# A change to a kernel

A Trainium2 kernel in Tile for eight cores. Each change is traced through the code before it is run; then its result is given, and at the end why.

## The inputs

From the reference program:

~~~python
kernel_name = 'mk_seq_preln_d2_jaxref_r8_64d589'
~~~

The reference program's inputs, by name, type and shape, before any split over the cores:

~~~text
L0_attn_x: bfloat16 [4, 1024, 128]
L0_attn_q_heads: bfloat16 [128, 128]
L0_attn_k_heads: bfloat16 [128, 128]
L0_attn_v_heads: bfloat16 [128, 128]
L0_attn_output_proj: bfloat16 [128, 128]
L0_ffn_Wfc_s: bfloat16 [128, 512]
L0_ffn_bfc_s: bfloat16 [512]
L0_ffn_Wproj_s: bfloat16 [512, 128]
L0_ffn_bproj_s: bfloat16 [128]
L0_ffn_Wr: bfloat16 [128, 8]
L0_ffn_Wfc: bfloat16 [8, 128, 512]
L0_ffn_bfc: bfloat16 [8, 512]
L0_ffn_Wproj: bfloat16 [8, 512, 128]
L0_ffn_bproj: bfloat16 [8, 128]
L1_attn_Wq: bfloat16 [128, 16, 64]
L1_attn_Wkv_down: bfloat16 [128, 32]
L1_attn_Wk_up: bfloat16 [32, 16, 64]
L1_attn_Wv_up: bfloat16 [32, 16, 64]
L1_attn_Wout: bfloat16 [16, 64, 128]
L1_ffn_gate_w: bfloat16 [16, 128]
L1_ffn_expert_bias: bfloat16 [16]
L1_ffn_w_gate: bfloat16 [16, 128, 128]
L1_ffn_w_up: bfloat16 [16, 128, 128]
L1_ffn_w_down: bfloat16 [16, 128, 128]
L1_ffn_shared_gate_w: bfloat16 [128, 128]
L1_ffn_shared_up_w: bfloat16 [128, 128]
L1_ffn_shared_down_w: bfloat16 [128, 128]
~~~

## The kernel

This version passes the check below. Parts that the changes do not touch are left out, as marked.

~~~python
import math
import ml_dtypes
import numpy as np
import concourse.bass as bass
import concourse.tile as tile
from concourse import mybir
from concourse.libnrt import PhysicalAddress
from concourse.replica_groups import get_dma_mask_from_physical, logical_to_physical_core_id
BF = mybir.dt.bfloat16
F32 = mybir.dt.float32
AF = mybir.ActivationFunctionType
OP = mybir.AluOpType
# ... lines 13 to 24 left out
def _consts():
    ident = np.eye(128)
# ... lines 27 to 35 left out
    blob = np.concatenate([ident, e.reshape(128, -1), bsel.reshape(128, -1), row0], 1)
# ... lines 37 to 48 left out
def kernel(tc, ins, outs):
# ... lines 50 to 56 left out
    thr_d = nc.inline_tensor(np.ascontiguousarray(pos.reshape(8, 128, 1)), name="c_thr")
    key_d = nc.inline_tensor(np.ascontiguousarray(pos.reshape(1, 1024)), name="c_key")
    rmh_d = nc.inline_tensor(np.repeat(np.eye(16, dtype=np.float32), 8, 0), name="c_rmh")
    scratch = [nc.dram_tensor(n, sh, dt) for n, sh, dt in (
# ... lines 61 to 65 left out
    with (
        tc.sbuf_pool(name="const", bufs=1) as cp,
        tc.tile_pool(name="pS", bufs=2, space=PSUM) as pS,
        tc.tile_pool(name="pY", bufs=1, space=PSUM) as pY,
        tc.tile_pool(name="pM", bufs=2, space=PSUM) as pM,
        nc.allow_low_precision(reason="bf16 matmul operands"),
    ):
        work_pool = tc.sbuf_pool(name="work", bufs=1)
        wp = work_pool.__enter__()
# ... lines 75 to 84 left out
        ident = cp.tile([128, 128], BF, name="ident")[:]
# ... lines 86 to 94 left out
        nc.scalar.dma_start(out=ident, in_=blob_d[:, 0:128])
# ... lines 96 to 154 left out
        def layernorm(xin, T, xn, tag):
# ... lines 156 to 161 left out
                nc.vector.bn_aggr(out=mv[:, t, :], in_=st[:, t, :])
            nc.vector.tensor_scalar(out=ve[:], in0=mv[:, :, 1], scalar1=1e-5, scalar2=None, op0=OP.add)
            nc.gpsimd.tensor_tensor(out=rs[:], in0=ve[:], in1=mhalf[:, 0:T], op=OP.pow)
            for t in range(T):
                nc.vector.tensor_scalar(out=xn[:, t, :], in0=xin[:, t, :], scalar1=mv[:, t, 0:1],
                                        scalar2=rs[:, t:t + 1], op0=OP.subtract, op1=OP.mult)
        def misc(shape, dt=F32):
            return pM.tile(shape, dt, name="misc", tag="misc")
        wqu = cp.tile([128, 128], BF, name="wqu")
# ... lines 171 to 177 stand in the diff
        qv0 = cp.tile([128, 2, 4, 512], BF, name="qv0")
        def ln0(hf):
            js = slice(4 * hf, 4 * hf + 4)
            T = 4
            xin, xn = xall[:, js, :], xn0[:, js, :]
            st = wp.tile([128, T, 6], F32, name=f"sta{hf}")
            mv = wp.tile([128, T, 2], F32, name=f"mva{hf}")
            ve = wp.tile([128, T], F32, name=f"vea{hf}")
# ... lines 186 to 193 left out
            nc.vector.tensor_scalar(out=ve[:], in0=mv[:, :, 1], scalar1=1e-5, scalar2=None, op0=OP.add)
            nc.gpsimd.tensor_tensor(out=rs[:], in0=ve[:], in1=mhalf[:, 0:T], op=OP.pow)
            yield
            for t in range(T):
                nc.vector.tensor_scalar(out=xn[:, t, :], in0=xin[:, t, :], scalar1=mv[:, t, 0:1],
                                        scalar2=rs[:, t:t + 1], op0=OP.subtract, op1=OP.mult)
            yield
        def p0_t(hf):
            tp = misc([128, 4, 128], BF)
            for j in range(4):
                nc.tensor.transpose(tp[:, j, :], xn0[:, 4 * hf + j, :], ident)
# ... lines 205 to 210 left out
        def p0_q(hf, mm, v, qp=None, cp_=None):
            qp = misc([128, 512])[:] if qp is None else qp
            for k in range(2):
                nc.tensor.matmul(qp[:, 256 * k:256 * k + 256].rearrange("p (j c) -> p j c", j=4), lhsT=wqm[:, v, 2 * mm + k, :],
                                 rhs=xn0T[:, 4 * hf:4 * hf + 4, 0:64], start=(k == 0), stop=(k == 1), skip_group_check=True)
            (cp_ or nc.vector.tensor_copy)(out=qv0[:, v, 2 * mm:2 * mm + 2, 256 * hf:256 * hf + 256],
                                           in_=qp.rearrange("p (k c) -> p k c", k=2))
        def p0_v(hf):
            vp = misc([128, 4, 128])
            for j in range(4):
                nc.tensor.matmul(vp[:, j, :], lhsT=xn0T[:, 4 * hf + j, :], rhs=wkv0[:, 1, :], start=(j == 0), stop=(j == 3),
                                 skip_group_check=True)
            nc.vector.tensor_copy(out=v0[:, 4 * hf:4 * hf + 4, :], in_=vp[:])
        def wom_build():
            wTp = misc([128, 128], BF)
            nc.tensor.transpose(wTp[:], w4[:, 3, :], ident)
            nc.vector.tensor_copy(out=woT[:], in_=wTp[:])
            for m in range(4):
                nc.vector.tensor_scalar(out=wom[:, m, :], in0=woT[:], scalar1=rm[:, m:m + 1], scalar2=None, op0=OP.mult)
        l1 = ln0(1)
        with tc.manual_schedule(engines={mybir.EngineType.PE, mybir.EngineType.DVE}):
# ... lines 232 to 239 left out
            for i in range(2):
                nc.tensor.transpose(wTp[:, i, :], w4[:, i, :], ident)
# ... lines 242 to 253 left out
            p0_k(0, pY.tile([128, 512], F32, name="kp", tag="SS")[:], nc.scalar.copy)
            p0_q(0, 0, 0, pS.tile([128, 512], F32, name="sp", tag="S")[:])
            p0_q(0, 0, 1, pS.tile([128, 512], F32, name="sp", tag="S")[:], nc.scalar.copy)
            wTp = misc([128, 2, 128], BF)
            nc.tensor.transpose(wTp[:, 0, :], w4[:, 2, :], ident)
# ... lines 259 to 262 left out
        x2 = [wp.tile([128, 2, 128], F32, name=f"x2_{q}") for q in range(2)]
        xn1T = [wp.tile([128, 256], BF, name=f"xn1T_{q}") for q in range(2)]
        gate0 = [wp.tile([128, 2, 8], F32, name=f"gate0_{q}") for q in range(2)]
        gT = [wp.tile([128, 2, 128], BF, name=f"gT_{q}") for q in range(2)]
        xn2T = [wp.tile([128, 256], BF, name=f"xn2T_{q}") for q in range(2)]
        qv1 = cp.tile([128, 2, 4, 512], BF, name="qv1")
        Lt = cp.tile([128, 8, 2, 64], BF, name="Lt")
        Ln = cp.tile([128, 8, 32], BF, name="Ln")
        Lt2 = Lt[:].rearrange("p j s c -> p j (s c)")
# ... lines 272 to 282 stand in the diff
        wvo = cp.tile([128, 4, 128], BF, name="wvo")
        wkv4 = cp.tile([128, 4, 32], BF, name="wkv4")
        gwT = cp.tile([128, 16], F32, name="gwT")
        wgT, wuT, wdT = [cp.tile([128, 17, 128], BF, name=f"wT{i}") for i in range(3)]
        def late():
            for q in range(2):
                nc.gpsimd.memset(gpad[q][:], 0.0)
                nc.gpsimd.memset(gpad[q][:, :, 0:1], 1.0)
            nc.vector.tensor_copy(out=identf[:], in_=ident)
# ... lines 292 to 297 left out
        def prep_a():
            nc.vector.tensor_copy(out=wrf[:], in_=wr[:])
            tp = misc([128, 8, 128], BF)
            for a in range(8):
                nc.tensor.transpose(tp[:, a, :], wq1[:, 128 * a:128 * a + 128], ident)
            nc.vector.tensor_copy(out=wqT[:], in_=tp[:])
        def prep_b():
            tp = misc([128, 2, 8, 32], BF)
            for i, w in enumerate((wku, wvu)):
                for a in range(8):
                    nc.tensor.transpose(tp[:, i, a, :], w[:, 128 * a:128 * a + 128], ident[0:32, 0:32])
            nc.vector.tensor_copy(out=wkuT[:], in_=tp[:])
        def prep_c(b):
            f = misc([128, 8, 32])
            for a in range(8):
                nc.tensor.matmul(f[:, a, :], lhsT=wqT[64 * b:64 * b + 64, a, :], rhs=wkuT[64 * b:64 * b + 64, 0, a, :],
                                 start=(a == 0), stop=(a == 7), skip_group_check=True)
            nc.vector.tensor_copy(out=wf1[:, b].rearrange("d (a b) c -> d a b c", b=2)[:, :, b, :], in_=f[:])
        def prep_d(b):
            f = misc([128, 4, 128])
            for a in range(8):
                h = 2 * a + b
                g, r = h // 4, h % 4
                nc.tensor.matmul(f[32 * r:32 * r + 32, g, :], lhsT=wkuT[64 * b:64 * b + 64, 1, a, :], rhs=wou[64 * b:64 * b + 64, a, :],
                                 start=(g == 0), stop=(g == 3), skip_group_check=True, tile_position=(64 * b, 32 * r))
            for r in (b, b + 2):
                nc.vector.tensor_copy(out=wvo[32 * r:32 * r + 32], in_=f[32 * r:32 * r + 32])
        def prep_e():
            nc.vector.tensor_copy(out=wkv4[:], in_=wkv[:].unsqueeze(1).to_broadcast([128, 4, 32]))
            tp = misc([128, 16], BF)
            nc.tensor.transpose(tp[:], gw[:], ident[0:16, 0:16])
            nc.vector.tensor_copy(out=gwT[:], in_=tp[:])
        def prep_f(tl, o, a, n):
            tp = misc([128, 8, 128], BF)
            for k in range(n):
                nc.tensor.transpose(tp[:, k, :], tl[:, a + k, :], ident)
# ... lines 334 to 338 left out
        def norm(st, s, SSr, ysb, yn):
            hi, lo = SSr
            R = misc([128, 2, 256])
            for gl in range(2):
                for k, rr in enumerate((hi, lo)):
                    nc.tensor.matmul(R[:, gl, :], lhsT=BSEL[:, 2 * s + gl, :], rhs=rr[:], start=(gl == 0 and k == 0),
                                     stop=(k == 1), skip_group_check=True)
            nc.vector.tensor_tensor(out=yn[:, 2 * s:2 * s + 2, :], in0=ysb[s][:], in1=R[:], op=OP.mult)
        def oproj(yn, wo, xres, xout):
            op_ = misc([128, 2, 128])
            for t in range(2):
                for g in range(4):
                    nc.tensor.matmul(op_[:, t, :], lhsT=yn[:, g, t:256:2], rhs=wo[:, g, :], start=(t == 0 and g == 0),
                                     stop=(g == 3), skip_group_check=True)
            nc.vector.tensor_tensor(out=xout[:], in0=op_[:], in1=xres, op=OP.add)
        def rec_of(SS, qt):
            src = SS
            if qt == 0:
                src = wp.tile([128, 256], F32, name="ssb", tag="ssb", bufs=2)
                nc.vector.tensor_copy(out=src[:], in_=SS[:])
            rec = wp.tile([128, 256], F32, name="rec", tag="rec", bufs=2)
            nc.vector.reciprocal(out=rec[:], in_=src[:])
            hi = wp.tile([128, 256], BF, name="rhi", tag="rhi", bufs=2)
            nc.vector.tensor_copy(out=hi[:], in_=rec[:])
            lo = wp.tile([128, 256], BF, name="rlo", tag="rlo", bufs=2)
            nc.vector.tensor_tensor(out=lo[:], in0=rec[:], in1=hi[:], op=OP.subtract)
            return hi, lo
        def post(L, qt, SSr, ysb):
# ... lines 367 to 375 left out
            def c3():
# ... lines 377 to 381 left out
                else:
                    (nc.scalar.copy if qt else nc.vector.tensor_copy)(out=xn3T[qt][:].rearrange("d (t p) -> d t p", t=2), in_=tp[:])
                st["xf"] = wp.tile([128, 2, 128], F32, name="xf", tag="xf", bufs=2)
                nc.vector.tensor_copy(out=st["xf"][:], in_=tp[:])
            def c4():
                ne = (8, 16)[L]
                lp = misc([128, 2, ne])
                for t in range(2):
                    nc.tensor.matmul(lp[:, t, :], lhsT=st["xf"][:, t, :], rhs=(wrf, gwT)[L][:], start=(t == 0), stop=(t == 1),
                                     skip_group_check=True)
                (router0, router1)[L](qt, lp)
            def c5():
                if L == 0:
                    tp = misc([128, 2, 128], BF)
                    for t in range(2):
                        nc.tensor.transpose(tp[:, t, :], gpad[qt][:, t, :], ident)
                    nc.vector.tensor_copy(out=gT[qt][:], in_=tp[:])
                else:
                    tp = misc([16, 2, 128], BF)
                    for t in range(2):
                        nc.tensor.transpose(tp[:, t, :], gp1[qt][:, t, :], ident)
                    nc.vector.tensor_copy(out=gT1[qt][:].rearrange("e (t p) -> e t p", t=2), in_=tp[:])
            return [c0, c1, c2, c3, c4, c5]
        def router0(qt, lp):
            lg = wp.tile([128, 2, 8], F32, name="lg", tag="lg", bufs=2)
            nc.vector.tensor_copy(out=lg[:], in_=lp[:])
            m8 = wp.tile([128, 2, 8], F32, name="m8", tag="m8", bufs=2)
            for t in range(2):
                nc.vector.max(out=m8[:, t, :], in_=lg[:, t, :])
            df = wp.tile([128, 2, 4], F32, name="df", tag="df", bufs=2)
            nc.vector.tensor_tensor(out=df[:, :, 0:1], in0=m8[:, :, 0:1], in1=m8[:, :, 1:2], op=OP.subtract)
            nc.scalar.activation(df[:, :, 1:2], df[:, :, 0:1], AF.Tanh, scale=0.5)
            nc.vector.tensor_scalar(out=df[:, :, 2:3], in0=df[:, :, 1:2], scalar1=-0.5, scalar2=0.5, op0=OP.mult, op1=OP.add)
            ga = wp.tile([128, 2, 8], F32, name="ga", tag="ga", bufs=4)
            for t in range(2):
                nc.vector.tensor_scalar(out=ga[:, t, :], in0=lg[:, t, :], scalar1=m8[:, t, 0:1], scalar2=df[:, t, 1:2],
                                        op0=OP.is_ge, op1=OP.mult)
            gb = wp.tile([128, 2, 8], F32, name="gb", tag="gb", bufs=4)
            for t in range(2):
                nc.vector.tensor_scalar(out=gb[:, t, :], in0=lg[:, t, :], scalar1=m8[:, t, 1:2], scalar2=df[:, t, 2:3],
                                        op0=OP.is_ge, op1=OP.mult)
            nc.vector.tensor_tensor(out=gate0[qt][:], in0=ga[:], in1=gb[:], op=OP.add)
            nc.vector.tensor_copy(out=gpad[qt][:, :, 1:9], in_=gate0[qt][:])
        def router1(qt, lp):
            sc = wp.tile([128, 4, 2, 16], F32, name="sc", tag="sc", bufs=2)
            nc.scalar.activation(sc[:, 0], lp[:], AF.Tanh, scale=0.5)
            nc.vector.tensor_scalar(out=sc[:, 1], in0=sc[:, 0], scalar1=0.5, scalar2=0.5, op0=OP.mult, op1=OP.add)
            nc.vector.tensor_tensor(out=sc[:, 2], in0=sc[:, 1], in1=ebias[:].unsqueeze(1).to_broadcast([128, 2, 16]), op=OP.add)
            m8 = wp.tile([128, 2, 12], F32, name="m81", tag="m81", bufs=2)
            for t in range(2):
                nc.vector.max(out=m8[:, t, 0:8], in_=sc[:, 2, t, :])
                nc.vector.scalar_tensor_tensor(out=sc[:, 3, t, :], in0=sc[:, 2, t, :], scalar=m8[:, t, 7:8], in1=sc[:, 1, t, :],
# ... lines 434 to 441 stand in the diff
        def at(n, fn):
            bg.setdefault(n, []).append(fn)
        def attn_items(L, kT, qv, vsl, scale):
            state = {}
            ysbs = {}
            for qt in range(2):
                nb = len(UNITS[qt])
                for s in range(2):
                    for bi, units in enumerate(UNITS[qt]):
                        stp = {}
                        for p in range(2):
                            def pre(qt=qt, s=s, units=units, p=p):
                                S = pS.tile([128, 2, 512], F32, name="S", tag="S")
                                off = 0
                                for (j, qo, n) in units:
                                    for rl in range(2):
                                        nc.tensor.matmul(
# ... lines 459 to 461 left out
                                            start=True, stop=(j < 4 * qt), skip_group_check=True)
                                    if j >= 4 * qt:
                                        for rl in range(2):
                                            hs = slice(64 * rl, 64 * rl + 64)
                                            nc.tensor.matmul(
                                                S[:, rl, off:off + 2 * n].rearrange("a (g n) -> a g n", g=2)[:, :, 0:64],
                                                lhsT=mneg[hs, :], rhs=ident[hs, hs].unsqueeze(1).to_broadcast([64, 2, 64]),
                                                start=False, stop=True, skip_group_check=True)
                                    off += 2 * n
                                return S
                            def act(S, qt=qt, units=units, p=p, stp=stp):
                                tot = sum(2 * n for _, _, n in units)
                                P = wp.tile([128, 2, 512], BF, name="P", tag="P", bufs=6)
                                nc.scalar.activation(P[:, :, 0:tot], S[:, :, 0:tot], AF.Exp, scale=scale)
                                stp[p] = P
                            def pst(qt=qt, s=s, units=units, bi=bi, nb=nb, stp=stp, n=len(items) + 0):
                                if bi == 0:
                                    state["Y"] = pY.tile([128, 2, 256], F32, name="Y", tag="Y")
                                    if s == 0:
                                        state["SS"] = pY.tile([128, 256], F32, name="SS", tag="SS")
                                Y, SS = state["Y"], state["SS"]
                                off = 0
                                for ui, (j, qo, n_) in enumerate(units):
                                    first = bi == 0
                                    last = bi == nb - 1 and ui == len(units) - 1
                                    for r in range(4):
                                        nc.tensor.matmul(
                                            Y[32 * r:32 * r + 32, :, qo:qo + n_], lhsT=vsl(j, r),
                                            rhs=stp[r % 2][:, r // 2, off:off + 2 * n_].rearrange("a (g n) -> a g n", g=2),
                                            start=first, stop=last, skip_group_check=True, tile_position=(0, 32 * r))
                                    for gl in range(2):
                                        for r in range(4):
                                            rt = (r + 2) % 4
                                            nc.tensor.matmul(
                                                SS[32 * rt:32 * rt + 32, qo:qo + n_], lhsT=E[:, 2 * s + gl, :],
                                                rhs=stp[r % 2][:, r // 2, off + gl * n_:off + gl * n_ + n_],
                                                start=first and s == 0 and gl == 0, stop=last and s == 1 and gl == 1,
                                                skip_group_check=True, tile_position=(0, 32 * rt))
                                    off += 2 * n_
                                if bi == nb - 1:
                                    y = wp.tile([128, 2, 256], F32, name="ysb", tag="ysb", bufs=4)
                                    (nc.scalar.copy if qt * s else nc.vector.tensor_copy)(out=y[:], in_=Y[:])
                                    ysbs[qt, s] = y
                                    if s == 1:
                                        SSr = rec_of(SS, qt)
                                        cl = post(L, qt, SSr, [ysbs[qt, 0], ysbs[qt, 1]])
                                        offs = ((5, 7, 9, 13, 15, 21) if L == 0 else (4, 6, 7, 11, 13, 16)) if qt == 0 else ((3, 4, 5, 7, 9, 13) if L == 0 else (3, 4, 5, 7, 8, 10))
                                        for o_, c in zip(offs, cl):
                                            at(cur[0] + o_, c)
                            items.append((pre, act, pst if p == 1 else None))
        cur = [0]
        def ffn0_items():
            for qt in range(2):
                stt = {}
                order = [1, 2, 3, 4, 5, 6, 7, 8, 0]
                for k, e in enumerate(order):
                    hold = {}
                    def pre(qt=qt, e=e):
                        F = pS.tile([128, 4, 256], F32, name="F", tag="S")
                        for hc in range(4):
                            nc.tensor.matmul(F[:, hc, :], lhsT=wfc[:, e, hc:512:4], rhs=xn1T[qt][:], start=(hc % 2 == 0),
                                             stop=True, skip_group_check=True)
                        return F
                    def act(F, hold=hold):
                        h = wp.tile([128, 4, 256], BF, name="h", tag="h", bufs=3)
                        nc.scalar.activation(h[:], F[:], AF.Gelu_apprx_tanh)
                        hold["h"] = h
                    def pst(qt=qt, e=e, k=k, hold=hold, stt=stt):
                        h = hold["h"]
                        if k % 2 == 0:
                            tg = ("Y", "SS")[(k // 2) % 2]
                            stt["o"] = pY.tile([128, 2, 2, 128], F32, name="o" + tg, tag=tg)
                        o = stt["o"]
                        for t in range(2):
                            for hc in range(4):
                                nc.tensor.matmul(o[:, t, k % 2, :], lhsT=h[:, hc, 128 * t:128 * t + 128], rhs=wpj[:, e, hc, :],
                                                 start=(k % 2 == 0 and t == 0 and hc == 0), stop=(hc == 3 and e > 0),
                                                 skip_group_check=True)
                            if e == 0:
                                nc.tensor.matmul(o[:, t, k % 2, :], lhsT=gT[qt][:, t, :], rhs=bpj[:], start=False, stop=True,
                                                 skip_group_check=True)
                        if k % 2 == 1:
                            for t in range(2):
                                for kk in range(2):
                                    ee = e - 1 + kk
                                    nc.vector.scalar_tensor_tensor(
                                        out=x2[qt][:, t, :], in0=o[:, t, kk, :], scalar=gate0[qt][:, t, ee - 1:ee],
                                        in1=(x1 if ee == 1 else x2)[qt][:, t, :], op0=OP.mult, op1=OP.add)
                        if e == 0:
                            nc.vector.tensor_tensor(out=x2[qt][:], in0=o[:, :, 0, :], in1=x2[qt][:], op=OP.add)
                            xn = ln_chain(x2[qt], f"c{qt}", BF)
                            offs = (3, 4, 5, 6, 7) if qt == 0 else (3, 5, 7, 7, 9)
                            for o_, c in zip(offs, (lambda: mid_a(qt, xn), lambda: mid_b(qt), lambda: mid_q(qt, 0),
                                                    lambda: mid_q(qt, 1), lambda: keys1(xo1[qt], 1, qt))):
                                at(cur[0] + o_, c)
                    items.append((pre, act, pst))
        def mid_a(qt, xn):
            tp = misc([128, 2, 128], BF)
            for t in range(2):
                nc.tensor.transpose(tp[:, t, :], xn[:, t, :], ident)
            (nc.vector.tensor_copy if qt else nc.scalar.copy)(out=xn2T[qt][:].rearrange("d (p t) -> d t p", t=2), in_=tp[:])
# ... lines 563 to 565 left out
        def mid_q(qt, gg):
            for v in range(2):
                qp = misc([128, 2, 256])
                for k in range(2):
                    g = 2 * gg + k
                    nc.tensor.matmul(qp[:, k, :], lhsT=wf1[:, v, 4 * g:4 * g + 4, :].rearrange("d r c -> d (r c)"), rhs=xn2T[qt][:],
                                     start=(k == 0), stop=(k == 1), skip_group_check=True)
                dst = qv1[:, v, 2 * gg:2 * gg + 2, 256 * qt:256 * qt + 256]
                if qt == 0 and v == 0:
                    nc.scalar.copy(out=dst, in_=qp[:])
                else:
                    nc.vector.tensor_copy(out=dst, in_=qp[:])
        def keys1(src, side, qt):
            m_ = misc([128, 512])
            lp, np_ = m_[:, 0:256], m_[:, 256:384].rearrange("p (j c) -> p j c", j=4)
            hs = slice(64 * side, 64 * side + 64)
            nc.tensor.matmul(lp, lhsT=wkv4[:].rearrange("d r c -> d (r c)"), rhs=src[:], start=True, stop=True, skip_group_check=True)
            for j in range(4):
                nc.tensor.matmul(np_[hs, j, :], lhsT=src[:, 64 * j:64 * j + 64], rhs=wkv[:],
                                 start=False, stop=(j == 3), skip_group_check=True, tile_position=(0, 64 * side))
            cp_ = nc.scalar.copy if qt == 0 else nc.vector.tensor_copy
            cp_(out=Lt[:, 4 * qt:4 * qt + 4, side, :], in_=lp.rearrange("p (j c) -> p j c", c=64))
# ... lines 588 to 611 stand in the diff
                n //= 2
                nc.vector.tensor_tensor(out=a[:, 0:n], in0=a[:, 0:n], in1=a[:, n:2 * n], op=OP.max)
            nc.vector.tensor_reduce(out=dst, in_=a[:, 0:n], axis=mybir.AxisListType.X, op=OP.max)
        def sqchunk(m):
            if m == 0:
# ... lines 617 to 624 stand in the diff
        def sq_q0():
            qp = misc([128, 512])
            for hf in range(2):
                nc.tensor.matmul(qp[:, 256 * hf:256 * hf + 256].rearrange("p (j c) -> p j c", j=4), lhsT=wqu[:],
                                 rhs=xn0T[:, 4 * hf:4 * hf + 4, 0:64], start=(hf == 0), stop=True, skip_group_check=True)
            nc.scalar.square(out=sqq[:], in_=qp[:])
        def blockmax(k, rhs, dst):
            bp = misc([128, 512])
            nc.tensor.matmul(bp[:], lhsT=b832[:, 128 * k:128 * k + 128], rhs=rhs, start=True, stop=True)
            nc.vector.tensor_reduce(out=dst, in_=bp[:], axis=AXX, op=OP.max)
        def squares(src, tag):
# ... lines 636 to 642 stand in the diff
        held = {}
        def st_a():
            held["k"] = squares(kT0[:].rearrange("p a b -> p (a b)"), "k")
        def st_b():
            blockmax(0, sqq[:], fl[:, 0:1])
            blockmax(0, held["k"][:, 0:512], tmx[:, 0:1])
        def st_c():
            blockmax(0, held["k"][:, 512:1024], tmx[:, 1:2])
            join(0, 1)
# ... lines 652 to 660 left out
        def verdict():
# ... lines 662 to 666 left out
            nc.vector.tensor_tensor(out=bs[:, 0, :], in0=recvf[:, :, 0], in1=recvf[:, :, 1], op=OP.mult)
            nc.vector.tensor_tensor(out=bs[:, 1, :], in0=bp[:], in1=recvf[:, :, 3], op=OP.mult)
# ... lines 669 to 674 left out
            nc.vector.tensor_reduce(out=cs[:], in_=cp_[:], axis=mybir.AxisListType.X, op=OP.add)
# ... lines 676 to 693 left out
        def ffn1_items():
            for qt in range(2):
                stt = {}
                for k in range(9):
                    def pre(qt=qt, es=ES[k]):
                        G = pS.tile([128, 2, 2, 256], F32, name="G", tag="S")
                        for i, w in enumerate((wgT, wuT)[0:1 + qt]):
                            for ei, e in enumerate(es):
                                nc.tensor.matmul(G[:, i, ei, :], lhsT=w[:, e, :], rhs=xn3T[qt][:], start=(ei == 0), stop=True,
                                                 skip_group_check=True)
                        return G
                    def act(G, qt=qt, k=k, es=ES[k], stt=stt):
                        ne = len(es)
                        sg = wp.tile([128, 2, 256], BF, name="sg", tag="sg", bufs=4)
                        nc.scalar.activation(sg[:, 0:ne, :], G[:, 0, 0:ne, :], AF.Silu)
                        hh = wp.tile([128, 2, 256], BF, name="hh", tag="hh", bufs=4)
                        if qt == 0:
                            nc.vector.tensor_tensor(out=hh[:, 0:ne, :], in0=u0[:, es[0]:es[-1] + 1, :], in1=sg[:, 0:ne, :], op=OP.mult)
# ... lines 712 to 730 stand in the diff
                        nc.vector.tensor_tensor(out=yb[qt][:].rearrange("p (t d) -> p t d", t=2), in0=stt["acc"][:],
# ... lines 732 to 740 stand in the diff
        nc.gpsimd.memset(ones1[:], 1.0)
        nc.gpsimd.memset(recvf[:], 0.0)
        with tc.collective(replica_groups=groups, shared_outs=[xo1[0][:], xo1[1][:], recv[:], recvf[:]], sems=5) as cc:
            def send_pair(qt):
                for arm in tc.SwitchCoreId([POOL], n=256):
                    me = arm.logical
                    ph = logical_to_physical_core_id(me ^ 1, arm.node_id_4)
                    pa = PhysicalAddress.from_phys(ph, node_id=arm.node_id_4)
# ... lines 749 to 778 left out
            attn_items(1, Lt2, qv1, lambda j, r: Ln[:, j, :], 0.125)
            ffn1_items()
            NA = 40
            at(0, lambda: p0_v(0))
            at(2, lambda: (p0_q(0, 1, 0), p0_q(0, 1, 1)))
            at(0, lambda: next(l1))
            at(0, late)
            at(2, lambda: p0_t(1))
            at(4, lambda: p0_k(1))
            at(6, lambda: (p0_q(1, 0, 0), p0_q(1, 0, 1)))
            at(8, lambda: p0_v(1))
            at(8, wom_build)
            at(10, lambda: (p0_q(1, 1, 0), p0_q(1, 1, 1)))
            fill += [prep_a, prep_b, lambda: prep_c(0), lambda: prep_c(1), lambda: prep_d(0), lambda: prep_d(1), prep_e]
# ... lines 793 to 799 stand in the diff
            at(95, send_flags)
            at(108, verdict)
            with tc.manual_schedule(engines={mybir.EngineType.PE}):
                tiles = {0: items[0][0](), 1: items[1][0]()}
                N = len(items)
                for n in range(N):
                    cur[0] = n
                    pre, act, pst = items[n]
                    act(tiles.pop(n))
                    if n + 2 < N:
                        tiles[n + 2] = items[n + 2][0]()
                    if pst:
# ... lines 812 to 819 stand in the diff
                        elif 58 + 10 <= n < 98 and fill2:
                            work += [fill2.pop(0) for _ in range(min(1, len(fill2)))]
                    with tc.high_priority(offset=PRI):
                        for fn in hot:
                            fn()
                    for fn in work:
                        fn()
                    if n == NA + 17:
                        assert not fill
                while lagq:
                    cur[0] += 1
                    lagq.pop(0)()
                while bg:
                    for fn in bg.pop(min(bg)):
                        fn()
# ... lines 835 to 837 left out
        with tc.If(okv < 2048):
            _safe_path(tc, ins, out, dict(
                wkv0=wkv0, wqu=wqu, woT=woT, wfc=wfc, wpj=wpj, bpj=bpj, wrf=wrf, gwT=gwT, wf1=wf1, wkv=wkv, wvo=wvo, wgT=wgT, wuT=wuT,
                wdT=wdT, ident=ident, identf=identf, ebias=ebias, mhalf=mhalf), scratch, (thr_d, key_d, rmh_d), pS, pM, cp)
def _safe_path(tc, ins, out, W, scratch, consts, pS, pM, cp):
# ... lines 843 to 845 left out
    ident, identf = W["ident"], W["identf"]
    AX = mybir.AxisListType.X
    x = ins["L0_attn_x"]
    with tc.sbuf_pool(name="fbc", bufs=1) as fc, tc.sbuf_pool(name="fb", bufs=1) as fp:
        def misc(shape, dt=F32):
            return pM.tile(shape, dt, name="misc", tag="misc")
# ... lines 852 to 858 left out
        def ln(xin, dt):
# ... lines 860 to 865 left out
            nc.vector.tensor_scalar(out=rs[:], in0=mv[:, 1:2], scalar1=1e-5, scalar2=None, op0=OP.add)
            nc.gpsimd.tensor_tensor(out=rs[:], in0=rs[:], in1=W["mhalf"][:, 0:1], op=OP.pow)
            nc.vector.tensor_scalar(out=xn[:], in0=xin, scalar1=mv[:, 0:1], scalar2=rs[:], op0=OP.subtract, op1=OP.mult)
            return xn
        def tr(xn, dst, f32=False):
            tp = misc([128, 128], F32 if f32 else BF)
            nc.tensor.transpose(tp[:], xn, identf[:] if f32 else ident)
            nc.vector.tensor_copy(out=dst, in_=tp[:])
            return tp
        def attn(scores, vrhs, w, scale, mk, y):
            for h in range(16):
                S = pS.tile([128, 2, 512], F32, name="fS", tag="S")
                scores(h, S)
                sb = sb_
                nc.vector.tensor_tensor(out=sb[:], in0=S[:].rearrange("p a b -> p (a b)"), in1=mk[:], op=OP.add)
# ... lines 881 to 884 left out
                nc.scalar.activation(P[:].rearrange("p a b -> p (a b)"), sb[:], AF.Exp, scale=scale, accum_out=m[:, 1:2])
                nc.vector.reciprocal(out=m[:, 2:3], in_=m[:, 1:2])
                tp = misc([128, 8, 128], BF)
                for j in range(8):
                    nc.tensor.transpose(tp[:, j, :], P[:, j, :], ident)
# ... lines 890 to 894 left out
                nc.vector.tensor_scalar(out=y[:, h * w:h * w + w], in0=o[:], scalar1=m[:, 2:3], scalar2=None, op0=OP.mult)
        def causal(i):
# ... lines 897 to 899 left out
            nc.vector.tensor_scalar(out=mk[:], in0=keyi[:], scalar1=th[:], scalar2=-1e30, op0=OP.is_gt, op1=OP.mult)
            return mk
        def loads(pairs):
            for dst, src in pairs:
                nc.sync.dma_start(out=dst, in_=src)
# ... lines 905 to 921 left out
        with tc.For_i(0, 4, 1) as b:
# ... lines 923 to 925 left out
            with tc.For_i(0, 8, 1) as i:
# ... lines 927 to 935 left out
                def sc0(h, S):
                    qh = fp.tile([128, 128], BF, name="fqh")
                    nc.vector.tensor_scalar(out=qh[:], in0=qT[:], scalar1=rmh[:, h:h + 1], scalar2=None, op0=OP.mult)
# ... lines 939 to 947 left out
                nc.vector.tensor_tensor(out=x1[:], in0=op_[:], in1=xt[:], op=OP.add)
# ... lines 949 to 957 left out
                m8 = fp.tile([128, 8], F32, name="fm8")
                nc.vector.max(out=m8[:], in_=lg[:])
                df = fp.tile([128, 4], F32, name="fdf")
                nc.vector.tensor_tensor(out=df[:, 0:1], in0=m8[:, 0:1], in1=m8[:, 1:2], op=OP.subtract)
                nc.scalar.activation(df[:, 1:2], df[:, 0:1], AF.Tanh, scale=0.5)
                nc.vector.tensor_scalar(out=df[:, 2:3], in0=df[:, 1:2], scalar1=-0.5, scalar2=0.5, op0=OP.mult, op1=OP.add)
                ga = fp.tile([128, 8], F32, name="fga")
                nc.vector.tensor_scalar(out=ga[:], in0=lg[:], scalar1=m8[:, 0:1], scalar2=df[:, 1:2], op0=OP.is_ge, op1=OP.mult)
                gb = fp.tile([128, 8], F32, name="fgb")
                nc.vector.tensor_scalar(out=gb[:], in0=lg[:], scalar1=m8[:, 1:2], scalar2=df[:, 2:3], op0=OP.is_ge, op1=OP.mult)
                gt = fp.tile([128, 8], F32, name="fgt")
                nc.vector.tensor_tensor(out=gt[:], in0=ga[:], in1=gb[:], op=OP.add)
# ... lines 970 to 976 left out
                for e in (1, 2, 3, 4, 5, 6, 7, 8, 0):
                    F = pS.tile([128, 4, 128], F32, name="fF", tag="S")
                    for hc in range(4):
                        nc.tensor.matmul(F[:, hc, :], lhsT=W["wfc"][:, e, hc:512:4], rhs=xb[:], start=(hc == 0), stop=True,
                                         skip_group_check=True)
# ... lines 982 to 986 left out
                    if e:
                        nc.vector.scalar_tensor_tensor(out=x2[:], in0=o[:], scalar=gt[:, e - 1:e], in1=(x1 if e == 1 else x2)[:],
                                                       op0=OP.mult, op1=OP.add)
                    else:
                        nc.tensor.matmul(o[:], lhsT=gT[:], rhs=W["bpj"][:], start=False, stop=True)
                        nc.vector.tensor_tensor(out=x2[:], in0=o[:], in1=x2[:], op=OP.add)
# ... lines 993 to 1004 left out
        with tc.For_i(0, 4, 1) as b:
# ... lines 1006 to 1008 left out
            with tc.For_i(0, 8, 1) as i:
# ... lines 1010 to 1029 left out
                nc.vector.tensor_tensor(out=x3[:], in0=op_[:], in1=x2[:], op=OP.add)
# ... lines 1031 to 1036 left out
                sc = fp.tile([128, 4, 16], F32, name="hsc")
                nc.scalar.activation(sc[:, 0], lp[:], AF.Tanh, scale=0.5)
                nc.vector.tensor_scalar(out=sc[:, 1], in0=sc[:, 0], scalar1=0.5, scalar2=0.5, op0=OP.mult, op1=OP.add)
                nc.vector.tensor_tensor(out=sc[:, 2], in0=sc[:, 1], in1=W["ebias"][:], op=OP.add)
                m8 = fp.tile([128, 10], F32, name="hm8")
                nc.vector.max(out=m8[:, 0:8], in_=sc[:, 2])
                nc.vector.scalar_tensor_tensor(out=sc[:, 3], in0=sc[:, 2], scalar=m8[:, 7:8], in1=sc[:, 1], op0=OP.is_ge, op1=OP.mult,
                                               accum_out=m8[:, 8:9])
                nc.vector.reciprocal(out=m8[:, 9:10], in_=m8[:, 8:9])
                gt = fp.tile([128, 16], F32, name="hgt")
                nc.vector.tensor_scalar(out=gt[:], in0=sc[:, 3], scalar1=m8[:, 9:10], scalar2=2.826, op0=OP.mult, op1=OP.mult)
                ya = fp.tile([128, 128], F32, name="hya")
                yo = fp.tile([128, 128], BF, name="hyo")
                for e in range(17):
                    G = pS.tile([128, 2, 128], F32, name="fG", tag="S")
                    for k, wt in enumerate((W["wgT"], W["wuT"])):
                        nc.tensor.matmul(G[:, k, :], lhsT=wt[:, e, :], rhs=xb[:], start=(k == 0), stop=True, skip_group_check=True)
                    sg = fp.tile([128, 128], BF, name="hsg")
                    nc.scalar.activation(sg[:], G[:, 0, :], AF.Silu)
                    hh = fp.tile([128, 128], BF, name="hhh")
                    nc.vector.tensor_tensor(out=hh[:], in0=G[:, 1, :], in1=sg[:], op=OP.mult)
                    o = misc([128, 128])
                    nc.tensor.matmul(o[:], lhsT=hh[:], rhs=W["wdT"][:, e, :], start=True, stop=True)
                    if e == 0:
                        nc.vector.tensor_tensor(out=ya[:], in0=o[:], in1=x3[:], op=OP.add)
                    else:
                        nc.vector.scalar_tensor_tensor(out=(yo if e == 16 else ya)[:], in0=o[:], scalar=gt[:, e - 1:e], in1=ya[:],
                                                       op0=OP.mult, op1=OP.add)
                loads([(out[bass.ds(b, 1)][0].rearrange("(j p) d -> j p d", p=128)[bass.ds(i, 1)][0], yo[:])])
~~~

## The check

Each version is built for the chip and then run in the instruction-level simulator with its race detector on. The run must end, and the outputs must be finite and agree with the reference within bounds. A version can fail by a data race, a semaphore race, a deadlock, NaN or inf, wrong values, a read of memory that it has not written, or a refusal by the build. The simulator fills memory that was never written with NaN and refuses most reads of bytes that still belong to an earlier tile. Tile gives a tile its slot at its first write; tiles of one tag take their slots in the order in which the code first writes them, while other ready work may be reordered; a deadlock over slots is found when the kernel is built. The race detector takes semaphore waits and drains, with what follows from them, as order. Queue order serves between TensorE's matmuls and transposes, except in the row-tile case below; on another engine it does not order a compute instruction's write after an earlier compute instruction's read, whatever the distance. It also counts as data races, when nothing orders them, two engines on one PSUM bank and 32-partition quadrant, reads included; two matmuls from different row tiles of one tiling mode into one bank and quadrant; and two Pool instructions in which different Q7 cores both read or both write the same 16 partitions, the cores being counted from each operand's start partition. A wait on an engine's compute instruction covers its earlier compute instructions. Most reads of SBUF or PSUM bytes last written under another tensor's name are refused, padding included.

## Change 1, to the kernel above

~~~diff
--- before.py
+++ after.py
@@ -171,7 +171,7 @@
         wkv0 = cp.tile([128, 2, 128], BF, name="wkv0")
         wom = cp.tile([128, 4, 128], BF, name="wom")
         woT = cp.tile([128, 128], BF, name="woT")
-        xn0 = wp.tile([128, 8, 128], BF, name="xn0")
+        xn0 = wp.tile([128, 8, 128], BF, name="xn0", tag="sqk")
         xn0T = cp.tile([128, 8, 128], BF, name="xn0T")
         kT0 = cp.tile([128, 8, 128], BF, name="kT0")
         v0 = cp.tile([128, 8, 128], BF, name="v0")
@@ -272,11 +272,12 @@
         yn1 = [wp.tile([128, 4, 256], BF, name=f"yn1_{q}") for q in range(2)]
         x3 = [wp.tile([128, 2, 128], F32, name=f"x3_{q}") for q in range(2)]
         xn3T = [wp.tile([128, 256], BF, name=f"xn3T_{q}") for q in range(2)]
+        gate1 = [wp.tile([128, 2, 16], F32, name=f"gate1_{q}") for q in range(2)]
         gp1 = [wp.tile([128, 2, 16], BF, name=f"gp1_{q}") for q in range(2)]
         gT1 = [wp.tile([16, 256], BF, name=f"gT1_{q}") for q in range(2)]
         yb = [wp.tile([128, 256], BF, name=f"yb_{q}") for q in range(2)]
         wrf = cp.tile([128, 8], F32, name="wrf")
-        wqT = wp.tile([128, 8, 128], BF, name="wqT")
+        wqT = wp.tile([128, 8, 128], BF, name="wqT", tag="sql")
         wkuT = wp.tile([128, 2, 8, 32], BF, name="wkuT")
         wf1 = cp.tile([128, 2, 16, 32], BF, name="wf1")
         nc.gpsimd.memset(wf1[:], 0.0)
@@ -434,8 +435,9 @@
                                                op0=OP.is_ge, op1=OP.mult, accum_out=m8[:, t, 8:9])
             nc.vector.reciprocal(out=m8[:, :, 9:10], in_=m8[:, :, 8:9])
             for t in range(2):
-                nc.vector.tensor_scalar(out=gp1[qt][:, t, :], in0=sc[:, 3, t, :], scalar1=m8[:, t, 9:10], scalar2=2.826,
+                nc.vector.tensor_scalar(out=gate1[qt][:, t, :], in0=sc[:, 3, t, :], scalar1=m8[:, t, 9:10], scalar2=2.826,
                                         op0=OP.mult, op1=OP.mult)
+            nc.vector.tensor_copy(out=gp1[qt][:], in_=gate1[qt][:])
         bg = {}
         fill = []
         items = []
@@ -588,24 +590,24 @@
             cp_(out=Ln[hs, 4 * qt:4 * qt + 4, :], in_=np_[hs])
         u0 = cp.tile([128, 17, 256], BF, name="u0", tag="w127")
         ES = [[0]] + [[2 * k - 1, 2 * k] for k in range(1, 9)]
-        def gates(qt, es):
+        gbs = [wp.tile([128, 16, 256], BF, name="gbs", tag="gbs")] * 2
+        def gates(qt, k):
+            es = ES[k]
             gb = misc([128, 2, 256])
             for ei, e in enumerate(es):
                 nc.tensor.matmul(gb[:, ei, :], lhsT=ident[0:16, e - 1:e].to_broadcast([16, 128]), rhs=gT1[qt][:], start=(ei == 0),
                                  stop=True, skip_group_check=True)
-            return gb
+            (nc.scalar.copy if qt else nc.vector.tensor_copy)(out=gbs[qt][:, es[0] - 1:es[-1], :], in_=gb[:])
         def up0(k):
             es = ES[k]
             U = misc([128, 2, 256])
             for ei, e in enumerate(es):
                 nc.tensor.matmul(U[:, ei, :], lhsT=wuT[:, e, :], rhs=xn3T[0][:], start=(ei == 0), stop=True, skip_group_check=True)
-            if k == 0:
-                nc.vector.tensor_copy(out=u0[:, 0:1, :], in_=U[:, 0:1, :])
+            if k in GATED0:
+                nc.vector.tensor_tensor(out=u0[:, es[0]:es[-1] + 1, :], in0=U[:], in1=gbs[0][:, es[0] - 1:es[-1], :], op=OP.mult)
             else:
-                gb = gates(0, es)
-                g0 = wp.tile([128, 2, 256], BF, name="g0", tag="ug", bufs=2)
-                nc.vector.tensor_copy(out=g0[:], in_=gb[:])
-                nc.vector.tensor_tensor(out=u0[:, es[0]:es[-1] + 1, :], in0=U[:], in1=g0[:], op=OP.mult)
+                nc.vector.tensor_copy(out=u0[:, es[0]:es[-1] + 1, :], in_=U[:, 0:len(es), :])
+        GATED0 = (1, 2, 3, 4)
         lagq = []
         def maxtree(a, n, dst):
             while n > 128:
@@ -617,8 +619,8 @@
                 held["a"] = wp.tile([128, 2048], BF, name="am", tag="am")
             a = held["a"]
             c = slice(512 * m, 512 * m + 512)
-            nc.gpsimd.tensor_tensor(out=a[:, c], in0=qv1[:, 0, m, :], in1=qv1[:, 1, m, :], op=OP.add)
-            nc.gpsimd.tensor_tensor(out=a[:, c], in0=a[:, c], in1=a[:, c], op=OP.mult)
+            nc.vector.tensor_tensor(out=a[:, c], in0=qv1[:, 0, m, :], in1=qv1[:, 1, m, :], op=OP.add)
+            nc.vector.tensor_tensor(out=a[:, c], in0=a[:, c], in1=a[:, c], op=OP.mult)
         sqq = wp.tile([128, 512], BF, name="sqq")
         tmx = wp.tile([128, 4], F32, name="tmx")
         AXX = mybir.AxisListType.X
@@ -636,7 +638,7 @@
             b = wp.tile([128, 1024], BF, name="sq" + tag, tag="sq" + tag)
             for k in range(2):
                 c = slice(512 * k, 512 * k + 512)
-                nc.gpsimd.tensor_tensor(out=b[:, c], in0=src[:, c], in1=src[:, c], op=OP.mult)
+                nc.vector.tensor_tensor(out=b[:, c], in0=src[:, c], in1=src[:, c], op=OP.mult)
             return b
         def join(k, col):
             nc.vector.tensor_tensor(out=fl[:, col:col + 1], in0=tmx[:, 2 * k:2 * k + 1], in1=tmx[:, 2 * k + 1:2 * k + 2], op=OP.max)
@@ -712,19 +714,34 @@
                         elif k == 0:
                             nc.vector.tensor_tensor(out=hh[:, 0:1, :], in0=G[:, 1, 0:1, :], in1=sg[:, 0:1, :], op=OP.mult)
                         else:
-                            gb = gates(1, es)
-                            sgg = wp.tile([128, 2, 256], BF, name="sgg", tag="ug", bufs=2)
-                            nc.vector.tensor_tensor(out=sgg[:], in0=gb[:], in1=sg[:], op=OP.mult)
-                            nc.vector.tensor_tensor(out=hh[:], in0=G[:, 1], in1=sgg[:], op=OP.mult)
+                            ug = wp.tile([128, 2, 256], BF, name="ug", tag="ug", bufs=3)
+                            nc.vector.tensor_tensor(out=ug[:], in0=G[:, 1], in1=gbs[1][:, es[0] - 1:es[-1], :], op=OP.mult)
+                            nc.vector.tensor_tensor(out=hh[:], in0=ug[:], in1=sg[:], op=OP.mult)
                         lagq.append(lambda: down(qt, k, es, hh, stt))
                     def down(qt, k, es, hh, stt):
                         if k == 0:
                             tg = ("Y", "SS")[qt]
                             stt["acc"] = pY.tile([128, 2, 128], F32, name="o" + tg, tag=tg)
+                        plain = qt == 0 and k > 0 and k not in GATED0
+                        o = misc([128, 2, 2, 128]) if plain else None
                         for t in range(2):
                             for ei, e in enumerate(es):
-                                nc.tensor.matmul(stt["acc"][:, t, :], lhsT=hh[:, ei, 128 * t:128 * t + 128], rhs=wdT[:, e, :],
-                                                 start=(k == 0 and t == 0), stop=(k == 8), skip_group_check=True)
+                                nc.tensor.matmul(o[:, t, ei, :] if plain else stt["acc"][:, t, :], lhsT=hh[:, ei, 128 * t:128 * t + 128],
+                                                 rhs=wdT[:, e, :], start=(t == 0 and ei == 0 if plain else k == 0 and t == 0),
+                                                 stop=(k == 8 or plain), skip_group_check=True)
+                        if plain:
+                            gy = wp.tile([128, 2, 2, 128], BF, name="gy", tag="gy", bufs=4)
+                            for t in range(2):
+                                for ei, e in enumerate(es):
+                                    nc.scalar.activation(gy[:, t, ei, :], o[:, t, ei, :], AF.Copy, scale=gate1[qt][:, t, e - 1:e])
+                            lagq.append(lambda: acc_gy(qt, k, gy, stt))
+                        elif k == 8:
+                            fin(qt, stt)
+                    def acc_gy(qt, k, gy, stt):
+                        for t in range(2):
+                            for kk in range(2):
+                                nc.tensor.matmul(stt["acc"][:, t, :], lhsT=ident, rhs=gy[:, t, kk, :], start=False, stop=(k == 8),
+                                                 skip_group_check=True)
                         if k == 8:
                             fin(qt, stt)
                     def fin(qt, stt):
@@ -732,9 +749,15 @@
                                                 in1=x3[qt][:], op=OP.add)
                         nc.scalar.copy(out=recv[:, qt, 0, :, 0, :], in_=yb[qt][:].rearrange("p (t d) -> p t d", t=2))
                         send_out(qt)
-                    def pst(first=(qt == 0 and k == 0)):
+                    def pst(first=(qt == 0 and k == 0), qt=qt, k=k):
                         if not first:
-                            lagq.pop(0)()
+                            todo = lagq[:-1]
+                            del lagq[:-1]
+                            for fn in todo:
+                                fn()
+                        if qt == 1 and k + 2 <= 8:
+                            for kk in ((1, 2) if k == 0 else (k + 2,)):
+                                at(cur[0], lambda kk=kk: gates(1, kk))
                     items.append((pre, act, pst))
         groups = [list(range(8))]
         ones1 = cp.tile([128, 1], BF, name="ones1")
@@ -793,7 +816,7 @@
             fT = lambda tl, o: [lambda a=a: prep_f(tl, o, a, min(8, 17 - a)) for a in range(0, 17, 8)]
             fill += fT(wun, wuT) + fT(wgn, wgT)
             fill2 = fT(wdn, wdT)
-            UPS = [84, 86, 88, 90, 92, 94, 95, 96, 97]
+            UPS = {81: [0], 83: [5], 85: [6], 86: [-1], 87: [7], 88: [-2], 89: [8], 90: [1], 91: [-3], 92: [2], 93: [-4], 94: [3], 96: [4]}
             cold = {28: [st_a], 66: [sq_q0], 74: [st_b], 76: [st_c, st_d], 88: [st_e], 90: [st_f]}
             for m in range(4):
                 cold.setdefault(68 + 2 * m, []).append(lambda m=m: sqchunk(m))
@@ -812,8 +835,8 @@
                         pst()
                     hot = bg.pop(n, [])
                     work = cold.pop(n, [])
-                    if n in UPS:
-                        work.append(lambda k=UPS.index(n): up0(k))
+                    for kk in UPS.get(n, ()):
+                        work.append(lambda kk=kk: up0(kk) if kk >= 0 else gates(0, -kk))
                     if n % 2 == 0 and not hot:
                         if 12 <= n < NA:
                             work += [fill.pop(0) for _ in range(min(1 if n < 26 else 2, len(fill)))]
~~~

### Trace

**Step 1. Hunks.**
- xn0 takes tag `sqk` in `wp` (bufs=1).
- wqT takes tag `sql`. New `gate1`, two F32 tiles [128,2,16].
- router1 writes `gate1` in F32, then copies it to `gp1`.
- One `gbs` tile [128,16,256] BF, listed twice. `gates(qt, k)` now copies its PSUM result into it. `up0` gates only k in `GATED0`.
- sqchunk and squares move from Pool to DVE.
- ffn1 for qt=1 multiplies G by `gbs`. `down` gains a "plain" path: misc tile `o`, `gy` (bufs=4), `acc_gy`.
- `pst` drains `lagq[:-1]` and schedules `gates(1, ..)`.
- UPS becomes a dict with new times.

**Step 2. Shared tags.** xn0 has 8·128·2 = 2048 bytes, and so does `b` in squares, `[128, 1024], BF`. Is xn0 still read once `sqk` is rewritten? Its last printed reader is `p0_t(1)` at n=2, and `28: [st_a]` writes the square later. wqT is read by `prep_c`, which sits in `fill`; `assert not fill` holds at n=57. A later `sql` writer would be among the st_ steps from 74 on, the one at 28 using "k". First writes follow code order and no reader of the old tile comes after the new one. Closed on the printed lines.

**Step 3. Item numbers.** `58 + 10 <= n < 98` and NA=40 place attention 1 at 58..97 and ffn1 at 98..115. The 40 attention items are 4·(nb0+nb1), so nb0+nb1=10. UNITS is not printed; causal widths of 256, 192, 128 and 64 for qt=0, each taking twice its width (`off += 2 * n`), pack into 3 bins of 512, leaving 7. Then qt=0 covers 58..69 with its last pst at 69, and qt=1 ends at 97.

**Step 4. First use of xn3T, gT1 and gbs for qt=0.** Offsets (4, 6, 7, 11, 13, 16) put c3 at 80, c4 at 82 and c5 at 85. `81: [0]` reads `xn3T[0]` after c3. `86: [-1]` reads `gT1[0]` after c5. `up0(1)` at 90 follows gates 1 at 86; up0(2) at 92 follows 88; up0(3) at 94 follows 91; up0(4) at 96 follows 93. Rows for k=1 are 0:2 and for k=4 are 6:8, matching `gbs[0][:, es[0] - 1:es[-1], :]`. The dict's nonnegative values are 0 to 8, each once, so u0 is whole before n=98, except that act 98 needs only row 0. Ungated rows use `U[:, 0:len(es), :]`, which is one row for k=0. u0 shares tag `w127` with a tile whose line is left out; its new first write is at 81 instead of 84. If that tile were wdn, fill2 empties at the even, non-hot items 68, 70 and 72, still earlier.

**Step 5. One gbs tile for both qt.** Can `gates(1, ..)` overwrite rows that `up0` still needs? The last such read is emitted at 96 and the first `gates(1, ..)` at 107. Both name the same tile, so Tile sees the write-after-read and makes ACT wait for DVE. No false second buffer is involved.

**Step 6. gates for qt=1.** c5 for qt=1 lands at 97+10=107 and was appended to `bg[107]` at n=97. The pst of k=0 runs at n=107 and does `at(cur[0], ...)` for 1 and 2, appended behind c5, and `hot = bg.pop(n, [])` comes after `pst()`. So gT1[1] is written before it is read. Act k=1 at 108 reads rows 0:2. At k=1 gates 3 goes to 108, used at 110; at k=6 gates 8 goes to 113, used at 115. At k=7, 9 <= 8 is false. Every row has a writer first.

**Step 7. Slot cycle on PE.** `pre(n+2)` needs G(n) released, hence `ug`, hence gates(1,k). For k=1, gates is on PE at item 107 and pre(110) at item 108, so it is ahead. The same holds for k=3 (108 before 110). For `o`, the misc slot is freed by ACT writing `gy`. Would gy need a later PE `acc_gy`? The plain k are 5, 6, 7, 8, four tiles for bufs=4, so none is reused.

**Step 8. lagq by hand.** k=0: [d0], not run. k=1: [d0,d1], runs d0. k=6: runs d5, which appends acc5, leaving [d6,acc5]. k=7 makes [d6,acc5,d7]; d6 and acc5 run, leaving [d7,acc6]. k=8 leaves [d8,acc7]. qt=1 k=0 (n=107): d8 and acc7 run, leaving [e0,acc8]. At k=1, e0 and acc8 run; acc8 calls `fin(0)` once, after all of qt=0. At the end [e8] remains and `while lagq` runs it, calling `fin(1)`. Is a term lost? d0 to d4 enter acc directly and 5 to 8 through gy, so none is.

**Step 9. PSUM groups.** acc is [128,2,128] F32, 1 KiB, in one bank; `k == 0 and t == 0` starts it. The clear covers the bank, so t=1 overwrites first and all later matmuls add, as the Trainium skill's PSUM page states. `o` is 2·2·128·4 = 2048 bytes, exactly a bank; its first matmul starts and the other three overwrite cleared columns. The four ACT reads are traced after the four matmuls, and same-bank pairs of two engines within a tile are serialized. qt=0 holds "Y" and qt=1 "SS", so the longer life of acc to n=108 does not clash.

**Step 10. Operands and values.** `scale=gate1[qt][:, t, e - 1:e]` is a [128,1] SBUF operand, which the ScalarE page of the Trainium skill allows; Copy sits in every table set. hh columns 128t.. become output partitions for t, matching `gate1[p, t]`. ident.T @ gy is gy, rounded once to bf16, comparable to the earlier bf16 gating. DVE takes at most one PSUM input in each new multiply. The in-place square has identical input and output patterns and no offset overlap.

**Step 11. Space.** Added: gbs 8192, gate1 256, gy 4096, ug 1024 bytes; saved: about 4096. That is near 9.5 KB per partition. The total cannot be formed because declarations are left out.

**Step 12. Weighing.** No fault is found. The riskiest new access is act k=1 of qt=1 reading `gbs[1]`, closed by `hot = bg.pop(n, [])` after `pst()` with c5 queued first. What remains is the unseen space total. The forecast is that the version passes.

Verdict before the run: it passes the check (chance of passing: 83 in 100).

### Result

The version passed the check.

## Why change 1 passed

A near version read memory that it had not written, or went out of bounds:

~~~text
concourse.bass_interp.WorkerFailure: Worker process crashed during simulation: 2 (exit code 1), 3 (exit code 1), 4 (exit code 1), 5 (exit code 1), 6 (exit code 1), 7 (exit code 1), 8 (exit code 1)
Worker 2 raised RuntimeError: Attempt to read data for sbuf tensor gT1_1_313 (id: 85) accessed memory that's uninitialized
(The other workers' errors are in this exception's `raised`, and on stderr.)
~~~

From that version to this one:

~~~diff
--- before.py
+++ after.py
@@ -758,5 +758,5 @@
                         if qt == 1 and k + 2 <= 8:
                             for kk in ((1, 2) if k == 0 else (k + 2,)):
-                                gates(1, kk)
+                                at(cur[0], lambda kk=kk: gates(1, kk))
                     items.append((pre, act, pst))
         groups = [list(range(8))]
~~~

The place where the near version breaks is the gate broadcast for qt=1. `gates(1, kk)` reads `gT1[1]`, which is written only by c5 of the second attention. That attention's last `pst` runs at item 97, and the offsets `(3, 4, 5, 7, 8, 10)` put c5 into `bg[107]`. Item 107 is also ffn1's qt=1, k=0 item, whose `pst` asks for gates 1 and 2.

In the main loop `pst()` stands before `hot = bg.pop(n, [])`. A direct call in `pst` would therefore trace the TensorE read of `gT1[1]` before any write to it. The near version has exactly that call, `gates(1, kk)`, and its message names `gT1_1_313` as uninitialized. The message names no instruction; the reader is likely the gates 1 matmul.

This version writes `at(cur[0], lambda kk=kk: gates(1, kk))`. The call joins `bg[107]` behind c5, and `for fn in hot` runs them in that order, so Tile sees the write first. The result is still in time: act k=1, at 108, reads `gbs[1]` rows 0:2, and later gates come two items ahead of their use.

The rule, that most reads need an earlier write, comes from the check's text and the message; the order comes from the code.

On a chip. No chip run of this version is shown, and a pass in the simulator leaves that open.

The trace in hindsight. The forecast was right, and step 6 decided it: c5 queued first in `bg[107]`, the pop after `pst()`. The near version's message confirms that this is the sensitive order. Recounted: items 58..97 and 98..115, c5 at 107, gates 3 at 108 for use at 110, gates 8 at 113 for use at 115, the lagq contents, and 9472 bytes added per partition.

Step 2 rested partly on left-out lines for the later `sql` writer, steps 3 and 4 on the unprinted UNITS and on the `w127` holder, step 11 on an unformable space total. The pass settles that the version builds within space and that these tags and slots meet no fault in the simulator.

To carry over. When a callback is moved into an item's `pst`, compare where the loop runs `pst()` with where it pops the queue that holds the callback's producer. If both fall on the same item number, check which was queued first.
